# A change to a kernel

A Trainium2 kernel in raw Bass. Each change is traced through the code before it is run; then its result is given, and at the end why.

## The inputs

From the reference program:

~~~python
kernel_name = 'mk_gnn_resnorm_d4_gnn_r8_1d918b'
~~~

The reference program's inputs, by name, type and shape:

~~~text
x: float32 [12500, 64]
src: int32 [200000]
dst: int32 [200000]
edge_attr_32: float32 [200000, 32]
edge_type_16: int32 [200000]
L0_gnn_W1: float32 [64, 256]
L0_gnn_b1: float32 [256]
L0_gnn_W2: float32 [256, 64]
L0_gnn_b2: float32 [64]
L1_gnn_mW1: float32 [160, 128]
L1_gnn_mb1: float32 [128]
L1_gnn_mW2: float32 [128, 64]
L1_gnn_mb2: float32 [64]
L1_gnn_uW1: float32 [128, 128]
L1_gnn_ub1: float32 [128]
L1_gnn_uW2: float32 [128, 64]
L1_gnn_ub2: float32 [64]
L2_gnn_Wl1: float32 [64, 128]
L2_gnn_Wr1: float32 [64, 128]
L2_gnn_b1: float32 [128]
L2_gnn_gamma1: float32 [128]
L2_gnn_beta1: float32 [128]
L2_gnn_Wl2: float32 [128, 64]
L2_gnn_Wr2: float32 [128, 64]
L2_gnn_b2: float32 [64]
L3_gnn_weight: float32 [16, 64, 64]
~~~

## The kernel

This version passes the check below. Parts that the changes do not touch are left out, as marked.

~~~python
from contextlib import ExitStack
import concourse.bass as bass
from concourse import mybir
from concourse.alu_op_type import AluOpType as ALU
F32 = mybir.dt.float32
I32 = mybir.dt.int32
I16 = mybir.dt.int16
ACT = mybir.ActivationFunctionType
AX = mybir.AxisListType
N = 12500
E = 200000
D = 64
H = 128
DE = 32
R = 16
P = 128
GROUP = 8
SUPER = GROUP * P
SLOTS = 4
SUPERS = -(-E // (SUPER * SLOTS)) * SLOTS
TURNS = SUPERS // SLOTS
CHUNKS = SUPERS * GROUP
UNIT = 250
HALF = UNIT // 2
UNITS = N // UNIT
WIN = P - DE
NPAD = N + P + 44
LAYERS = 5
LN_EPS = 1e-5
# ... lines 30 to 36 stand in the diff
               uW1, ub1, uW2, ub2, Wl1, Wr1, sb1, gamma, beta, Wl2, Wr2, sb2, Wrel, out):
    ctx = ExitStack()
    with ctx:
        def sb(name, shape, dt=F32):
            return ctx.enter_context(nc.sbuf_tensor(name, shape, dt))
# ... lines 42 to 50 left out
        dst_rows = dram("dst_rows", [1, (SUPERS + 2) * SUPER], I16)
        X = sb("X", [P, 2 * UNITS, D + 1])
        AGG = sb("AGG", [P, NPAD])
        HT = sb("HT", [P, N])
        INV = sb("INV", [P, 2 * UNITS])
        SRC = sb("SRC", [P, CHUNKS + SLOTS * GROUP], I32)
        IDX3 = sb("IDX3", [P, CHUNKS + SLOTS * GROUP], I32)
        DREL = sb("DREL", [P, SUPERS + 1, GROUP])
        FIRST = sb("FIRST", [P, SUPERS + 2])
        FIRSTP = sb("FIRSTP", [P, SUPERS + 2])
        FIRST_I = sb("FIRST_I", [1, SUPERS + 2], I32)
# ... lines 62 to 65 left out
        OH = sb("OH", [P, 2, GROUP, WIN])
        DCUR = sb("DCUR", [P, GROUP])
        FCUR = sb("FCUR", [P, 1])
        MIXT = HT[:, 0:2 * SUPER].rearrange("p (b e) -> p b e", b=2)
        o = 2 * SUPER
        MIXW = HT[:, o:o + 2 * H].rearrange("p (b n) -> p b n", b=2)
        o += 2 * H
        MOREW = HT[0:WIN, o:o + H]
# ... lines 74 to 76 left out
        DROW = HT[0:WIN, o:o + SUPER].bitcast(I16).rearrange("p (b e) -> p b e", b=2)
# ... lines 78 to 86 left out
        IOTA = sb("IOTA", [P, P])
        PIOTA = sb("PIOTA", [P, 1])
        IDENT = sb("IDENT", [P, P])
        ONES = sb("ONES", [P, HALF])
        ZERO = sb("ZERO", [P, UNIT])
# ... lines 92 to 113 left out
        Z = sb("Z", [P, UNIT])
        XU = sb("XU", [P, 2, D + 1])
        IU = sb("IU", [P, 2])
        XT = sb("XT", [D + 1, UNIT])
        POS = sb("POS", [P, 2 * UNIT])
        NEG = sb("NEG", [P, 2 * UNIT])
        HB = POS[:, 0:UNIT]
        Y = sb("Y", [P, 2, H])
        Y2 = sb("Y2", [P, 2, H])
        XS = sb("XS", [P, 2, D])
        ST6 = sb("ST6", [P, 2, 6])
        MV = sb("MV", [P, 2, 2])
# ... lines 126 to 128 left out
        RS = sb("RS", [P, 2])
        STG = sb("STG", [P, 2, R * D])
        GH = STG[:, 0, 0:2 * H].rearrange("p (a c) -> p a c", a=2)
        MM = STG[:, 0, 0:2 * SUPERS]
        MR = STG[:, 1, 0:2 * SUPERS]
        BST = sb("BST", [P, UNITS, 6])
        BMV = sb("BMV", [P, 2])
        BT = sb("BT", [P, 4])
# ... lines 137 to 143 stand in the diff
        PH = [pb("PH0", [P, SUPER]), pb("PH1", [P, SUPER])]
        PAG = [pb("PAG0", [P, 512]), pb("PAG1", [P, 512])]
# ... lines 146 to 151 stand in the diff
        x_loaded = sem("x_loaded")
        loaded = sem("loaded")
# ... lines 154 to 156 left out
        prep = sem("prep")
# ... lines 158 to 164 left out
        added = sem("added")
        pool_go, act_go, dve_go = sem("pool_go"), sem("act_go"), sem("dve_go")
# ... lines 167 to 171 left out
        hotT_ready = sem("hotT_ready")
# ... lines 173 to 178 left out
        staged = [sem(f"staged{p}") for p in range(LAYERS)]
        cleared = [sem(f"cleared{p}") for p in range(LAYERS)]
# ... lines 181 to 185 left out
        x_kept = [sem(f"x_kept{p}") for p in range(LAYERS)]
# ... lines 187 to 189 left out
        l0_hidden, l0_pos, l0_neg = sem("l0_hidden"), sem("l0_pos"), sem("l0_neg")
        l0_exp, l0_elu = sem("l0_exp"), sem("l0_elu")
# ... lines 192 to 195 left out
        l2_flipped, l2_kept, l2_stats = sem("l2_flipped"), sem("l2_kept"), sem("l2_stats")
        bn_step, bn_var, bn_root, bn_ready = sem("bn_step"), sem("bn_var"), sem("bn_root"), sem("bn_ready")
# ... lines 198 to 216 left out
        def within(at):
            return nc.s_assert_within(at, 0, N)
# ... lines 219 to 240 left out
        def _(sp):
            for h in range(SLOTS):
                sp.dma_start(IDXB[:, h, :], src_c[:, h * GROUP:(h + 1) * GROUP]).then_inc(idx_staged[h], 16)
            sp.dma_start(DI, dst_c).then_inc(x_in, 16)
            sp.dma_start(SRC[:, 0:CHUNKS], src_c).then_inc(src_in, 16)
            sp.dma_start(AGG[0:D, 0:N], xT).then_inc(loaded, 16)
# ... lines 247 to 250 left out
            sp.dma_start(near_tab[N:N + P, :], ZERO[:, 0:H]).then_inc(rows_out, 16)
            sp.dma_start(near_tab[N + P:NPAD, :], ZERO[0:NPAD - N - P, 0:H]).then_inc(rows_out, 16)
            sp.wait_ge(prep, ROWS_READY)
            sp.dma_start(dst_rows[0, 0:SUPERS * SUPER].rearrange("(p c) -> p c", p=P), DST16).then_inc(rows_out, 16)
            sp.dma_start(dst_rows[0, SUPERS * SUPER:].rearrange("(p c) -> p c", p=P),
                         ZERO[:, 0:GROUP].bitcast(I16)).then_inc(rows_out, 16)
            def stream(s, b):
                w0 = sp.value_load(FIRST_I[0:1, bass.ds(s, 1)], min_val=0, max_val=N)
                sp.dma_start(MIXT[WIN:P, b, :], efT[:, bass.ds(s * SUPER, SUPER)]).then_inc(ef_in[b], 16)
                sp.dma_start(DROW[:, b, :], dst_rows[:, bass.ds(s * SUPER, SUPER)].to_broadcast([WIN, SUPER]))\
                  .then_inc(ef_in[b], 16)
                sp.dma_start(MIXW[0:WIN, b, :], near_tab[bass.ds(w0, WIN), :]).then_inc(ef_in[b], 16)
                n = sp.value_load(WINS_I[0:1, bass.ds(s, 1)], min_val=1, max_val=P + 4)
                with sp.If(n > 1):
# ... lines 265 to 270 left out
                    sp.sem_inc(sp_go, 1)
# ... lines 272 to 275 left out
            for p in range(LAYERS):
                numbers = IDX3 if p == 4 else SRC
                if p == 4:
                    sp.wait_ge(prep, TABLES_READY)
                for h in range(SLOTS if p else 0):
                    sp.wait_ge(gathered[h], 16 * GROUP * TURNS * p)
                    sp.wait_ge(idx_staged[h], 16 * (TURNS + 1) * p)
                    sp.dma_start(IDXB[:, h, :], numbers[:, h * GROUP:(h + 1) * GROUP]).then_inc(idx_staged[h], 16)
                if p == 1:
                    sp.wait_ge(rows_out, ROWS_OUT)
                    sp.wait_ge(prep, TABLES_READY)
# ... lines 287 to 289 left out
                with sp.Fori(0, TURNS) as i:
                    for h in range(SLOTS):
                        sp.wait_ge(gathered[h], slot_gathered(p, i))
                        sp.sem_inc(sp_go, 1)
                        sp.dma_start(IDXB[:, h, :], numbers[:, bass.ds(i * (SLOTS * GROUP) + (SLOTS + h) * GROUP, GROUP)])\
                          .then_inc(idx_staged[h], 16)
                        if p == 1:
                            sp.wait_ge(pre_done, i * SLOTS + (h + 2))
                            sp.sem_inc(sp_go, 1)
# ... lines 299 to 303 left out
        def _(pool):
# ... lines 305 to 310 left out
            def gathers(p, i, h):
# ... lines 312 to 314 left out
                else:
                    pool.wait_ge(summed, i * SLOTS + (SUPERS * p + h + 1))
                pool.sem_inc(pool_go, 1)
                for j in range(GROUP):
                    pool.indirect_dma_start(
                        out=G[:, h, j, 0:tabs[p].shape[1]], out_offset=None, in_=tabs[p],
                        in_offset=bass.IndirectOffsetOnAxis(ap=IDXB[:, h, j:j + 1], axis=0),
                    ).then_inc(gathered[h], 16)
            tabs = [x, far_tab, x2_tab, h_tab, rel_tab]
            for p in range(LAYERS):
# ... lines 325 to 333 left out
                if p == 0:
                    for h in range(SLOTS):
                        gathers(0, 0, h)
                        if h == 0:
                            pool.wait_ge(prep, SPANS_READY)
                            nc.gpsimd.partition_all_reduce(MR, MM, P, RMAX).then_inc(spans_out, 1)
                    start = 1
                with pool.Fori(start, TURNS) as i:
                    for h in range(SLOTS):
# ... lines 343 to 348 stand in the diff
            def flip_copy(p, u):
                m = D + 1 if p == 1 else D
                act.wait_ge(flipped[p], u + 1)
                nc.scalar.activation(XT[0:m, :], PT[0:m, :], ACT.Copy).then_inc(flip_copied[p], 1)
            def tile_free(p, u):
# ... lines 354 to 366 stand in the diff
                    flip_copy(0, u)
                    tile_free(0, u)
                    act.wait_ge(l0_maps, u + 1)
                    nc.scalar.activation(STG[0:HALF, :, 0:2 * H], NA[0:HALF, :].rearrange("p (a c) -> p a c", a=2),
                                         ACT.Copy).then_inc(l0_maps_copied, 1)
                    act.wait_ge(l0_maps_copied, u + 1)
# ... lines 373 to 378 stand in the diff
                    act.wait_ge(l1_hidden, u + 1)
                    nc.scalar.activation(POS[:, 0:UNIT], NA[:, 0:UNIT], ACT.Relu, bias=ub1c[:, 0:1])\
                        .then_inc(l1_relu, 1)
                if stage == 3:
                    root(1, u)
# ... lines 384 to 389 stand in the diff
                    act.wait_ge(l2_products, u + 1)
                    for a in range(2):
                        last = nc.scalar.activation(Y2[0:HALF, a, :], NA[0:HALF, a * H:(a + 1) * H], ACT.Copy,
                                                    scale=IU[0:HALF, a:a + 1])
                    last.then_inc(l2_scaled, 1)
                    root(2, u)
                if stage == 3:
                    act.wait_ge(h_ready, u + 1)
                    act.dma_start(rows_of(h_tab, u), GH[0:HALF, :, :]).then_inc(stored[2], 16)
                    act.wait_ge(l2_flipped, u + 1)
                    act.sem_inc(act_go, 1)
# ... lines 401 to 406 stand in the diff
                    act.wait_ge(l3_products, u + 1)
                    for a in range(2):
                        last = nc.scalar.activation(Y2[0:HALF, a, 0:D], NB[0:HALF, a * D:(a + 1) * D], ACT.Copy,
                                                    scale=IU[0:HALF, a:a + 1])
                    last.then_inc(l3_scaled, 1)
# ... lines 412 to 415 left out
                if stage == 3:
                    flip_copy(3, u)
                    tile_free(3, u)
                    for a in range(2):
                        for k in (2 * a, 2 * a + 1):
                            c = slice(k % 2 * 512, k % 2 * 512 + 512)
                            act.wait_ge(l3_map, u * 4 + (k + 1))
                            nc.scalar.activation(STG[0:HALF, a, c], PH[a][0:HALF, c], ACT.Copy)\
                                .then_inc(l3_map_copied, 1)
                        act.wait_ge(l3_map_copied, u * 4 + (2 * a + 2))
# ... lines 426 to 431 stand in the diff
                    act.wait_ge(x_new[4], u + 1)
                    act.dma_start(rows_of(out, u), XS[0:HALF, :, :]).then_inc(stored[4], 16)
# ... lines 434 to 437 left out
            for p in range(LAYERS):
                act.sem_inc(stored[p], STORE[p])
            act.wait_ge(zero_ready, 1)
            nc.scalar.copy(AGG[D:P, 0:N].rearrange("p (u n) -> p u n", n=UNIT),
                           ZERO[D:P, :].unsqueeze(1).to_broadcast([P - D, UNITS, UNIT])).then_inc(agg_zero, 1)
            nc.scalar.copy(AGG[:, N:NPAD], ZERO[:, 0:NPAD - N]).then_inc(agg_zero, 1)
            act.wait_ge(loaded, ALL_LOADED)
# ... lines 445 to 451 stand in the diff
                    act.wait_ge(bn_ready, 1)
                    act.wait_ge(stored[2], all_stored(2))
                with act.Fori(0, TURNS) as i:
                    turn_units = units_of_turn(act, i)
                    for h in range(SLOTS):
                        if p == 1:
                            act.wait_ge(mixed, i * SLOTS + (SLOTS + h + 1))
                            nc.scalar.activation(HID[:, h % 2, :], HID[:, h % 2, :], ACT.Relu).then_inc(relu_done, 1)
# ... lines 460 to 467 stand in the diff
        @block.vector
        def _(dve):
            step = [0]
            def link(ins):
                step[0] += 1
                ins.then_inc(prep, 1)
                dve.wait_ge(prep, step[0])
# ... lines 475 to 477 left out
            nc.vector.memset(ZERO[:, :], 0.0).then_inc(zero_ready, 1)
            dve.wait_ge(x_in, 16)
            link(nc.vector.tensor_copy(DF, DI))
            DFv = DF.rearrange("p (s j) -> p s j", j=GROUP)
            link(nc.vector.tensor_reduce(MM[:, 0:SUPERS], DFv, AX.X, ALU.max))
            link(nc.vector.tensor_reduce(MR[:, 0:SUPERS], DFv, AX.X, ALU.min))
            link(nc.vector.tensor_scalar_mul(MM[:, SUPERS:], MR[:, 0:SUPERS], -1.0))
            link(nc.vector.memset(FIRST[:, SUPERS:], 0.0))
# ... lines 486 to 491 stand in the diff
            link(nc.vector.tensor_scalar(FIRSTP[:, :], FIRST[:, :], PIOTA[:, 0:1], None, ALU.add))
            link(nc.vector.tensor_copy(FIRST_I[:, :], FIRST[0:1, :]))
            link(nc.vector.tensor_tensor(DREL[:, 0:SUPERS, :], DFv,
                                         FIRST[:, 0:SUPERS].unsqueeze(2).to_broadcast([P, SUPERS, GROUP]),
                                         ALU.subtract))
            link(nc.vector.tensor_copy(DREL[:, SUPERS, :], DREL[:, 0, :]))
            assert WIN == 3 * 32 and N // 32 < 512
            link(nc.vector.tensor_tensor(FA[:, 0, 0:SUPERS], MR[0:1, 0:SUPERS], FIRST[0:1, 0:SUPERS], ALU.subtract))
            wins = WINS_I[:, 0:SUPERS]
            link(nc.vector.tensor_copy(wins, FA[:, 0, 0:SUPERS]))
            link(nc.vector.tensor_single_scalar(wins, wins, 5, ALU.logical_shift_right))
            link(nc.vector.tensor_scalar(wins, wins, 171.0, None, ALU.mult))
            link(nc.vector.tensor_single_scalar(wins, wins, 9, ALU.logical_shift_right))
            link(nc.vector.tensor_scalar(wins, wins, 1.0, None, ALU.add))
            link(nc.vector.memset(FA[:, :, :], float(N)))
            link(nc.vector.tensor_reduce(FA[:, 0, 0:TURNS], FIRST[0:1, 0:SUPERS].rearrange("p (i h) -> p i h", h=SLOTS),
                                         AX.X, ALU.min))
            a = 0
            for k in (1, 2, 4, 8, 16, 32):
                link(nc.vector.tensor_tensor(FA[:, 1 - a, 0:TURNS], FA[:, a, 0:TURNS], FA[:, a, k:k + TURNS], ALU.min))
                a = 1 - a
            link(nc.vector.tensor_scalar(FA[:, 1 - a, 0:TURNS], FA[:, a, 0:TURNS], -(UNIT - 1) / 2, 1.0 / UNIT,
                                         ALU.add, ALU.mult))
            link(nc.vector.tensor_scalar_max(FA[:, a, 0:TURNS], FA[:, 1 - a, 0:TURNS], 0.0))
            link(nc.vector.tensor_copy(DONE_I[:, 1:], FA[:, a, 0:TURNS]))
            link(nc.vector.memset(DONE_I[:, 0:2], 0))
            dve.wait_ge(rows_in, 16)
            link(nc.vector.tensor_copy(DST16, T1))
            assert step[0] == ROWS_READY, step[0]
            dve.wait_ge(products, 1)
            link(nc.vector.tensor_copy(mu[:, :], NA[:, 0:H]))
            link(nc.vector.tensor_copy(u1[D:D + 1, :], NB[0:1, 0:H]))
            dve.wait_ge(agg_zero, 2)
            dve.sem_inc(mixed, SLOTS)
# ... lines 526 to 538 stand in the diff
            far = dve.alloc_register("dve_far")
            steps = dve.alloc_register("dve_steps")
            more = dve.alloc_register("dve_more")
            for reg in (far, steps, more):
                dve.reg_mov(reg, 0)
            def far_link(ins):
                ins.then_inc(far_step, 1)
                dve.reg_add(steps, steps, 1)
                dve.wait_ge(far_step, dve.snap(steps))
                dve.sem_inc(dve_go, 1)
            def add_window(b, m, at):
                dst = AGG[0:m, bass.ds(at, WIN)]
                return nc.vector.tensor_tensor(dst, dst, PAG[b][0:m, 0:WIN], ALU.add)
            def add_super(p, s, h, m):
                b = h % 2
                w0 = dve.value_load(FIRST_I[0:1, bass.ds(s, 1)], min_val=0, max_val=N)
                n = dve.value_load(WINS_I[0:1, bass.ds(s, 1)], min_val=1, max_val=P + 4)
                dve.wait_ge(summed, s + (SUPERS * p + SLOTS + 1))
                dve.wait_ge(added, s + (SUPERS * p + 2))
                add_window(b, m, w0).then_inc(added, 1)
            def far_super(p, s, h, m):
                b = h % 2
                n = dve.value_load(WINS_I[0:1, bass.ds(s, 1)], min_val=1, max_val=P + 4)
                with dve.If(n > 1):
                    w0 = dve.value_load(FIRST_I[0:1, bass.ds(s, 1)], min_val=0, max_val=N)
                    dve.wait_ge(added, s + (SUPERS * p + 2))
                    far_link(nc.vector.tensor_scalar(DCUR[:, :], targets(s), 0.0, None, ALU.add))
                    with dve.Fori(1, n) as it:
                        far_link(nc.vector.tensor_scalar(DCUR[:, :], DCUR[:, :], -float(WIN), None, ALU.add))
                        one_hot(b, DCUR[:, :]).then_inc(far_hot, 1)
                        dve.reg_add(far, far, 1)
                        dve.wait_ge(far_summed, dve.snap(far))
                        far_link(add_window(b, m, within(w0 + it * WIN)))
                    one_hot(b, targets(s)).then_inc(far_hot, 1)
            def hot_T(t, b, uses, first=False):
                dve.wait_ge(ef_in[b], uses * 48)
# ... lines 575 to 582 stand in the diff
                    dve.wait_ge(pre_done, t + 2)
                    far_link(nc.vector.tensor_scalar(FCUR[:, :], FIRSTP[:, bass.ds(t, 1)], 0.0, None, ALU.add))
                    with dve.Fori(1, n) as it:
                        dve.reg_add(more, more, 1)
                        dve.wait_ge(more_done, dve.snap(more))
                        far_link(nc.vector.tensor_scalar(FCUR[:, :], FCUR[:, :], float(WIN), None, ALU.add))
                        nc.vector.tensor_scalar(MIXT[0:WIN, b, :], DROW[:, b, :], FCUR[0:WIN, 0:1], None,
                                                ALU.is_equal).then_inc(more_hot, 1)
                    dve.wait_ge(more_done, dve.snap(dve.snap(more) + 1))
                    dve.sem_inc(dve_go, 1)
            def move(dst, src_):
                return nc.vector.tensor_scalar(dst, src_, 1.0, None, ALU.mult)
            def steps_of(p, u, before=0):
                count = [before]
                def run(*instructions):
                    count[0] += 1
                    instructions[-1].then_inc(chain[p], 1)
                    dve.wait_ge(chain[p], u * CHAIN[p] + count[0])
# ... lines 601 to 616 stand in the diff
                dve.sem_inc(dve_go, 1)
                run(nc.vector.bn_aggr(MV[0:HALF, 0, :], ST6[0:HALF, 0, :]),
                    nc.vector.bn_aggr(MV[0:HALF, 1, :], ST6[0:HALF, 1, :]))
                nc.vector.tensor_scalar(VE[0:HALF, :], MV[0:HALF, :, 1], LN_EPS, None, ALU.add).then_inc(var_ready[p], 1)
# ... lines 621 to 624 left out
                for a_ in range(2):
                    last = nc.vector.tensor_scalar(XS[0:HALF, a_, :], Y[0:HALF, a_, 0:D], MV[0:HALF, a_, 0:1],
                                                   RS[0:HALF, a_:a_ + 1], ALU.subtract, ALU.mult)
                last.then_inc(x_new[p], 1)
                if p < 4:
                    dve.wait_ge(x_new[p], u + 1)
                    move(X[0:HALF, bass.ds(u * 2, 2), 0:D], XS[0:HALF, :, :]).then_inc(x_kept[p], 1)
            def inverse_norm(p, u, run, w, n, k):
                y = Y[0:HALF, :, 0:w]
                run(nc.vector.tensor_tensor(Y2[0:HALF, :, 0:w], y, y, ALU.mult))
                run(nc.vector.tensor_reduce(SS[0:HALF, :], Y2[0:HALF, :, 0:w], AX.X, ALU.add))
                nc.vector.tensor_scalar(VE[0:HALF, :], SS[0:HALF, :], NORM_FLOOR_SQ, None, ALU.max)\
                  .then_inc(var_ready[p], 1)
                dve.wait_ge(root_ready[p], u * n + (k + 1))
                run(nc.vector.reciprocal(RS[0:HALF, :], SQ[0:HALF, :]))
# ... lines 640 to 648 stand in the diff
                    for a_ in range(2):
                        last = nc.vector.tensor_scalar(NEG[:, a_ * UNIT:(a_ + 1) * UNIT],
                                                       NA[:, a_ * UNIT:(a_ + 1) * UNIT],
                                                       b1c[:, a_:a_ + 1], 0.0, ALU.add, ALU.min)
                    last.then_inc(l0_neg, 1)
                    degree = NB[0:HALF, 508:510]
                    move(X[0:HALF, bass.ds(u * 2, 2), D], degree)
                    run(nc.vector.tensor_scalar(IU[0:HALF, :], degree, 1.0, None, ALU.max))
                    run(nc.vector.reciprocal(SS[0:HALF, :], IU[0:HALF, :]))
# ... lines 658 to 664 stand in the diff
                    dve.wait_ge(y_ready[0], u + 1)
                    run(nc.vector.tensor_tensor(Y[0:HALF, :, 0:D], halves(NB[0:HALF, 0:2 * D]), XU[0:HALF, :, 0:D],
                                                ALU.add))
# ... lines 668 to 675 stand in the diff
                    run(nc.vector.tensor_tensor(Y[0:HALF, :, 0:D], halves(NB[0:HALF, 0:2 * D]), XU[0:HALF, :, 0:D],
                                                ALU.add))
# ... lines 678 to 685 stand in the diff
                    run(nc.vector.tensor_tensor(Y[0:HALF, :, :], halves(NB[0:HALF, 0:2 * H], H), Y2[0:HALF, :, :],
                                                ALU.add))
                    inverse_norm(2, u, run, H, 1, 0)
                    for a_ in range(2):
                        last = nc.vector.tensor_scalar(Y2[0:HALF, a_, :], Y[0:HALF, a_, :], RS[0:HALF, a_:a_ + 1],
                                                       None, ALU.mult)
                    last.then_inc(l2_normed, 1)
# ... lines 693 to 699 stand in the diff
                    dve.wait_ge(l2_kept, u + 1)
                    dve.sem_inc(dve_go, 1)
                    nc.vector.bn_stats(BST[:, bass.ds(u, 1), :].rearrange("p a c -> p (a c)"), NA[:, 0:UNIT])\
                      .then_inc(l2_stats, 1)
            def batch_norm():
                dve.wait_ge(l2_stats, UNITS)
                nc.vector.bn_aggr(BMV[:, :], BST[:, :, :].rearrange("p u c -> p (u c)")).then_inc(bn_step, 1)
                dve.wait_ge(bn_step, 1)
                nc.vector.tensor_scalar(BT[:, 0:1], BMV[:, 1:2], BN_EPS, None, ALU.add).then_inc(bn_var, 1)
                dve.wait_ge(bn_root, 1)
                nc.vector.reciprocal(BT[:, 2:3], BT[:, 1:2]).then_inc(bn_step, 1)
                dve.wait_ge(bn_step, 2)
                nc.vector.tensor_tensor(BSC[:, :], BT[:, 2:3], gam[:, :], ALU.mult).then_inc(bn_step, 1)
                dve.wait_ge(bn_step, 3)
                nc.vector.tensor_tensor(BT[:, 3:4], BMV[:, 0:1], BSC[:, :], ALU.mult).then_inc(bn_step, 1)
                nc.vector.tensor_tensor(BC[:, 0:1], BMV[:, 0:1], gam[:, :], ALU.mult).then_inc(bn_step, 1)
                nc.vector.tensor_tensor(BC[:, 1:2], BT[:, 1:2], bet[:, :], ALU.mult).then_inc(bn_step, 1)
                dve.wait_ge(bn_step, 6)
                nc.vector.tensor_tensor(BC[:, 2:3], BC[:, 1:2], BC[:, 0:1], ALU.subtract).then_inc(bn_step, 1)
# ... lines 719 to 738 stand in the diff
                    run(nc.vector.tensor_tensor(Y[0:HALF, :, 0:D], halves(NA[0:HALF, 0:2 * D]), Y2[0:HALF, :, 0:D],
                                                ALU.add))
                    add_normed(run, 0)
                    dve.sem_inc(dve_go, 1)
                if stage == 2:
                    run, done = steps_of(3, u, 5)
                    add_normed(run, 1)
# ... lines 746 to 753 stand in the diff
                    run(nc.vector.tensor_tensor(Y[0:HALF, :, 0:D], halves(NB[0:HALF, 0:2 * D]), XU[0:HALF, :, 0:D],
                                                ALU.add))
                    layer_norm(4, u, run)
                    done()
            node = [node0, node1, node2, node3, node4]
            for p in range(LAYERS):
# ... lines 760 to 767 stand in the diff
                    more_hot_T(0, 0)
                with dve.Fori(0, TURNS) as i:
                    turn_units = units_of_turn(dve, i)
                    for h in range(SLOTS):
                        if p == 1:
# ... lines 773 to 775 left out
                            nc.vector.tensor_tensor(HID[:, h % 2, :], PH[h % 2][:, :],
                                                    G[:, h, :, :].rearrange("p j c -> p (j c)"), ALU.add)\
                              .then_inc(mixed, 1)
                        if p == 3:
                            shift(p, i, h)
                        if h:
                            add_super(p, i * SLOTS + (h - 1), h - 1, m)
                        else:
                            with dve.If(i > 0):
                                add_super(p, nc.s_assert_within(i * SLOTS - 1, 0, SUPERS - 1), SLOTS - 1, m)
                        far_super(p, i * SLOTS + h, h, m)
# ... lines 787 to 795 stand in the diff
                dve.wait_ge(added, SUPERS * (p + 1) + 2)
                units(dve, left, UNITS, node[p])
                if p == 2:
                    batch_norm()
        @block.tensor
        def _(pe):
            def mm(dst, lhsT, rhs, start=True, stop=True):
                return nc.tensor.matmul(dst, lhsT, rhs, start=start, stop=stop, skip_group_check=True)
            def with_bias(dst, lhsT, rhs, bias):
                mm(dst, lhsT, rhs, stop=False)
                return mm(dst, ONES[0:1, 0:HALF], bias, start=False)
            def half(a):
                return slice(a * HALF, (a + 1) * HALF)
            pe.sem_inc(more_done, 1)
            pe.sem_inc(pre_done, 1)
            pe.wait_ge(loaded, ALL_LOADED)
            mm(NA[:, 0:H], mw2T[:, :], uw1b[:, :])
            mm(NB[0:1, 0:H], mb2c[:, :], uw1b[:, :]).then_inc(products, 1)
            pe.wait_ge(prep, PREP_READY)
            pe.sem_inc(pe_go, 1)
            far = pe.alloc_register("pe_far")
            more = pe.alloc_register("pe_more")
            for reg in (far, more):
                pe.reg_mov(reg, 0)
            def sum_window(p, h, m):
                msg = HID[:, h % 2, :].rearrange("p (j c) -> p j c", j=GROUP) if p == 1 else G[:, h, :, :]
                for j in range(GROUP):
                    last = mm(PAG[h % 2][0:m, 0:WIN], msg[:, j, 0:m], OH[:, h % 2, j, :], j == 0, j == GROUP - 1)
                return last
            def sum_super(p, i, h, n, m):
                pe.wait_ge(onehot_ready, i * SLOTS + (SUPERS * p + h + 1))
                pe.wait_ge(added, i * SLOTS + (SUPERS * p + h + 1))
                if p == 1:
                    pe.wait_ge(relu_done, i * SLOTS + (h + 1))
                elif p == 3:
                    pe.wait_ge(bn_relu, i * SLOTS + (h + 1))
                else:
                    pe.wait_ge(gathered[h], i * (16 * GROUP) + 16 * GROUP * (TURNS * p + 1))
                with pe.If(n > 1):
                    with pe.Fori(1, n) as it:
# ... lines 836 to 840 left out
                    pe.sem_inc(pe_go, 1)
                sum_window(p, h, m).then_inc(summed, 1)
            def pre(t, b, uses, first=False):
                n = pe.value_load(WINS_I[0:1, bass.ds(t, 1)], min_val=1, max_val=P + 4)
                pe.wait_ge(ef_in[b], uses * 48)
                pe.wait_ge(hotT_ready, t + 1)
                if not first:
                    pe.wait_ge(mixed, t + (SLOTS - 1))
                pe.sem_inc(pe_go, 1)
                for j in range(GROUP):
                    c = slice(j * P, (j + 1) * P)
                    last = mm(PH[b][:, c], MIXT[:, b, c], MIXW[:, b, :], j % 4 == 0, j % 4 == 3)
                last.then_inc(pre_done, 1)
                with pe.If(n > 1):
                    with pe.Fori(1, n) as it:
# ... lines 856 to 860 left out
                        for j in range(GROUP):
                            c = slice(j * P, (j + 1) * P)
                            last = mm(PH[b][:, c], MIXT[0:WIN, b, c], MOREW, False, j % 4 == 3)
                        last.then_inc(more_done, 1)
            def flip(p, tile, m):
                for a in range(2):
                    last = mm(PT[0:m, half(a)], tile[0:HALF, a, 0:m], IDENT[0:HALF, 0:HALF])
                last.then_inc(flipped[p], 1)
            def node0(u, stage):
                if stage == 1:
                    pe.wait_ge(staged[0], u + 1)
                    for a in range(2):
                        mm(NA[:, a * UNIT:(a + 1) * UNIT], w1[:, a * H:(a + 1) * H], Z[0:D, :])
                        last = mm(NB[0:HALF, 508 + a:509 + a], Z[D:D + 1, half(a)], ONES[D:D + 1, 0:1])
                    last.then_inc(l0_hidden, 1)
                if stage == 2:
                    pe.wait_ge(l0_elu, u + 1)
                    for a in range(2):
                        dst = NB[0:HALF, a * D:(a + 1) * D]
                        mm(dst, NEG[:, half(a)], w2[:, 0, :], stop=False)
                        mm(dst, NEG[:, UNIT + a * HALF:UNIT + (a + 1) * HALF], w2[:, 1, :], False, False)
                        last = mm(dst, ONES[0:1, 0:HALF], b2r, False)
                    last.then_inc(y_ready[0], 1)
                if stage == 3:
# ... lines 885 to 887 left out
                    for a in range(2):
                        last = with_bias(NA[0:HALF, a * 2 * H:(a + 1) * 2 * H], XT[0:D, half(a)], wfn[:, :], mb1r)
                    last.then_inc(l0_maps, 1)
                    pe.wait_ge(l0_maps_copied, u + 1)
                    pe.sem_inc(pe_go, 1)
            def node1(u, stage):
                if stage == 1:
                    pe.wait_ge(staged[1], u + 1)
                    flip(1, XU, D + 1)
                if stage == 2:
                    pe.wait_ge(flip_copied[1], u + 1)
                    mm(NA[:, 0:UNIT], u1[:, :], XT[:, :], stop=False)
                    mm(NA[:, 0:UNIT], mu[:, :], Z[:, :], False).then_inc(l1_hidden, 1)
                if stage == 3:
                    pe.wait_ge(l1_relu, u + 1)
                    for a in range(2):
                        last = with_bias(NB[0:HALF, a * D:(a + 1) * D], POS[:, half(a)], uw2[:, :], ub2r)
                    last.then_inc(y_ready[1], 1)
            def node2(u, stage):
                if stage == 1:
                    pe.wait_ge(staged[2], u + 1)
                    flip(2, XU, D)
                if stage == 2:
                    pe.wait_ge(flip_copied[2], u + 1)
                    for a in range(2):
                        mm(NA[0:HALF, a * H:(a + 1) * H], Z[0:D, half(a)], wl1[:, :])
                        last = with_bias(NB[0:HALF, a * H:(a + 1) * H], XT[0:D, half(a)], wr1[:, :], sb1r)
                    last.then_inc(l2_products, 1)
                if stage == 3:
                    pe.wait_ge(l2_normed, u + 1)
                    for a in range(2):
                        last = mm(NA[:, half(a)], Y2[0:HALF, a, :], IDENT[0:HALF, 0:HALF])
                    last.then_inc(l2_flipped, 1)
            def batch_norm_row():
                pe.wait_ge(bn_ready, 1)
                mm(NA[:, 0:H], BC[:, 2:3].to_broadcast([P, P]), IDENT[:, :]).then_inc(bn_rows, 1)
            def node3(u, stage):
                if stage == 1:
                    pe.wait_ge(staged[3], u + 1)
                    pe.wait_ge(l3_hot, u + 1)
                    for a in range(2):
                        mm(NB[0:HALF, a * D:(a + 1) * D], Z[:, half(a)], wl2[:, :])
                        last = with_bias(NA[0:HALF, a * D:(a + 1) * D], HB[:, half(a)], wr2[:, :], sb2r)
                    last.then_inc(l3_products, 1)
                if stage == 3:
# ... lines 933 to 935 left out
                    for k in range(4):
                        c = slice(k % 2 * 512, k % 2 * 512 + 512)
                        mm(PH[k // 2][0:HALF, c], XT[0:D, half(k // 2)], wrel[:, c]).then_inc(l3_map, 1)
            def node4(u, stage):
                if stage == 1:
                    pe.wait_ge(staged[4], u + 1)
                    for a in range(2):
                        last = mm(NB[0:HALF, a * D:(a + 1) * D], Z[0:D, half(a)], IDENT[0:D, 0:D])
                    last.then_inc(y_ready[4], 1)
# ... lines 945 to 998 left out
~~~

## The check

Each version is built for the chip and then run in the instruction-level simulator with its race detector on. The run must end, and the outputs must be finite and agree with the reference within bounds. A version can fail by a data race, a semaphore race, a deadlock, NaN or inf, wrong values, a read of memory that it has not written, or a refusal by the build. The simulator fills memory that was never written with NaN and refuses most reads of bytes that still belong to an earlier tile. The race detector takes semaphore waits and drains, with what follows from them, as order. Queue order serves between TensorE's matmuls and transposes, except in the row-tile case below; on another engine it does not order a compute instruction's write after an earlier compute instruction's read, whatever the distance. It also counts as data races, when nothing orders them, two engines on one PSUM bank and 32-partition quadrant, reads included; two matmuls from different row tiles of one tiling mode into one bank and quadrant; and two Pool instructions in which different Q7 cores both read or both write the same 16 partitions, the cores being counted from each operand's start partition. A wait on an engine's compute instruction covers its earlier compute instructions. Most reads of SBUF or PSUM bytes last written under another tensor's name are refused, padding included.

## Change 1, to the kernel above

~~~diff
--- before.py
+++ after.py
@@ -30,7 +30,7 @@
 BN_EPS = 1e-5
 NORM_FLOOR_SQ = 1e-24
 RMAX = bass.bass_isa.ReduceOp.max
-SPANS_READY, ROWS_READY, PREP_READY, TABLES_READY = 5, 31, 33, 35
+SPANS_READY, ROWS_READY, PREP_READY, TABLES_READY = 5, 33, 35, 38
 ROWS_OUT = 4 * 16
 CHAIN = [6, 4, 4, 12, 4]
 def gnn_kernel(nc, x, xT, src_c, dst_c, dst_r, type_c, efT, W1, b1, W2, b2, mW1, mb1, mW2T, mb2,
@@ -137,7 +137,6 @@
         BSC = sb("BSC", [P, 1])
         BSH = sb("BSH", [P, 1])
         BC = sb("BC", [P, 3])
-        CROW = sb("CROW", [P, H])
         GROW = sb("GROW", [P, H])
         def pb(name, shape):
             return ctx.enter_context(nc.psum_tensor(name, shape, F32))
@@ -146,6 +145,10 @@
         NA = pb("NA", [P, 512])
         NB = pb("NB", [P, 512])
         PT = NB[:, 256:256 + UNIT]
+        IOTA_P = PAG[0][:, P:P + WIN]
+        PIOTA_P = PAG[0][:, P + WIN:P + WIN + 1]
+        CROW_P = PAG[0][:, 2 * P:2 * P + H]
+        GROW_P = PAG[0][:, 2 * P + H:2 * P + 2 * H]
         x_in = sem("x_in")
         src_in = sem("src_in")
         rows_in = sem("rows_in")
@@ -343,6 +346,17 @@
                         gathers(p, i, h)
         @block.scalar
         def _(act):
+            def copy(dst, src_):
+                return nc.scalar.activation(dst, src_, ACT.Copy)
+            def fetch(p, u, m):
+                copy(Z[0:m, :], AGG[0:m, bass.ds(u * UNIT, UNIT)])
+                if p in (2, 3):
+                    copy(IU[0:HALF, :], INV[0:HALF, bass.ds(u * 2, 2)])
+                last = copy(XU[0:HALF, :, :] if p else XU[0:HALF, :, 0:D],
+                            X[0:HALF, bass.ds(u * 2, 2), :] if p else X[0:HALF, bass.ds(u * 2, 2), 0:D])
+                last.then_inc(staged[p], 1)
+                act.wait_ge(staged[p], u + 1)
+                copy(AGG[:, bass.ds(u * UNIT, UNIT)], ZERO[:, :]).then_inc(cleared[p], 1)
             def root(p, u, n=1, k=0):
                 act.wait_ge(var_ready[p], u * n + (k + 1))
                 nc.scalar.activation(SQ[0:HALF, :], VE[0:HALF, :], ACT.Sqrt).then_inc(root_ready[p], 1)
@@ -354,13 +368,16 @@
                 act.wait_ge(stored[p], u * STORE[p] + STORE[p])
                 act.sem_inc(act_go, 1)
             def node0(u, stage):
+                if stage == 0:
+                    fetch(0, u, D + 1)
                 if stage == 1:
                     act.wait_ge(l0_neg, u + 1)
                     for a in range(2):
                         last = nc.scalar.activation(POS[:, a * UNIT:(a + 1) * UNIT], NA[:, a * UNIT:(a + 1) * UNIT],
                                                     ACT.Relu, bias=b1c[:, a:a + 1])
                     last.then_inc(l0_pos, 1)
-                    nc.scalar.activation(NEG[:, :], NEG[:, :], ACT.Exp).then_inc(l0_exp, 1)
+                    act.wait_ge(l0_pos, u + 1)
+                    nc.scalar.activation(NA[:, 0:2 * UNIT], NEG[:, :], ACT.Exp).then_inc(l0_exp, 1)
                 if stage == 2:
                     root(0, u)
                 if stage == 3:
@@ -373,6 +390,8 @@
                     act.dma_start(rows_of(far_tab, u), STG[0:HALF, :, 0:H]).then_inc(stored[0], 16)
                     act.dma_start(rows_of(near_tab, u), STG[0:HALF, :, H:2 * H]).then_inc(stored[0], 16)
             def node1(u, stage):
+                if stage == 0:
+                    fetch(1, u, H)
                 if stage == 1:
                     flip_copy(1, u)
                 if stage == 2:
@@ -384,6 +403,8 @@
                     act.wait_ge(x_new[1], u + 1)
                     act.dma_start(rows_of(x2_tab, u), XS[0:HALF, :, :]).then_inc(stored[1], 16)
             def node2(u, stage):
+                if stage == 0:
+                    fetch(2, u, D)
                 if stage == 1:
                     flip_copy(2, u)
                 if stage == 2:
@@ -401,6 +422,7 @@
                     nc.scalar.activation(HT[:, bass.ds(u * UNIT, UNIT)], NA[:, 0:UNIT], ACT.Copy).then_inc(l2_kept, 1)
             def node3(u, stage):
                 if stage == 0:
+                    fetch(3, u, H)
                     nc.scalar.activation(HB, HT[:, bass.ds(u * UNIT, UNIT)], ACT.Relu,
                                          bias=BSH[:, 0:1], scale=BSC[:, 0:1]).then_inc(l3_hot, 1)
                 if stage == 1:
@@ -426,6 +448,8 @@
                         act.dma_start(rel_tab[bass.ds(u * (UNIT * R) + a * (HALF * R), HALF * R), :]
                                       .rearrange("(p r) d -> p (r d)", r=R), STG[0:HALF, a, :]).then_inc(stored[3], 16)
             def node4(u, stage):
+                if stage == 0:
+                    fetch(4, u, D)
                 if stage == 2:
                     root(4, u)
                 if stage == 3:
@@ -445,7 +469,10 @@
             act.dma_start(X[0:HALF, :, 0:D], x.rearrange("(a p) c -> p a c", p=HALF)).then_inc(x_loaded, 16)
             act.wait_ge(prep, TABLES_READY)
             act.sem_inc(act_go, 1)
+            act.wait_ge(x_loaded, 16)
             for p in range(LAYERS):
+                if p and p != 3:
+                    act.wait_ge(x_kept[p - 1], UNITS)
                 if p == 2:
                     act.wait_ge(ef_in[1], 48 * (SUPERS // 2 + 1))
                 if p == 3:
@@ -460,8 +487,12 @@
                         if p == 3:
                             act.wait_ge(bn_shifted, i * SLOTS + (h + 1))
                             nc.scalar.activation(G[:, h, :, :], G[:, h, :, :], ACT.Relu).then_inc(bn_relu, 1)
+                        if h == 0:
+                            act.wait_ge(added, i * SLOTS + (SUPERS * p + 2))
+                            act.sem_inc(act_go, 1)
                         stage_of_turn(act, turn_units, node[p], h)
                 left = first_left(act)
+                act.wait_ge(added, SUPERS * (p + 1) + 2)
                 units(act, left, UNITS, node[p])
                 if p == 2:
                     batch_norm_root()
@@ -486,6 +517,8 @@
             assert step[0] == SPANS_READY
             dve.wait_ge(const_pool, 4)
             link(nc.vector.tensor_scalar(IDENT[:, :], IOTA[:, :], PIOTA[:, 0:1], None, ALU.is_equal))
+            link(nc.vector.tensor_copy(IOTA_P, IOTA[:, 0:WIN]))
+            link(nc.vector.tensor_copy(PIOTA_P, PIOTA[:, :]))
             dve.wait_ge(spans_out, 1)
             link(nc.vector.memset(WINS_I[:, SUPERS:], 1))
             link(nc.vector.tensor_scalar_mul(FIRST[:, 0:SUPERS], MR[:, SUPERS:], -1.0))
@@ -526,13 +559,14 @@
             dve.sem_inc(added, 2)
             assert step[0] == PREP_READY, step[0]
             def one_hot(b, d):
-                return nc.vector.tensor_tensor(OH[:, b, :, :], IOTA[:, 0:WIN].unsqueeze(1).to_broadcast([P, GROUP, WIN]),
+                return nc.vector.tensor_tensor(OH[:, b, :, :], IOTA_P.unsqueeze(1).to_broadcast([P, GROUP, WIN]),
                                                d.unsqueeze(2).to_broadcast([P, GROUP, WIN]), ALU.is_equal)
             def targets(s):
                 return DREL[:, bass.ds(s, 1), :].rearrange("p a j -> p (a j)")
             one_hot(0, targets(0)).then_inc(onehot_ready, 1)
             dve.wait_ge(src_in, 16)
             dve.wait_ge(loaded, ALL_LOADED)
+            link(nc.vector.tensor_copy(GROW_P, GROW[:, :]))
             link(nc.vector.tensor_scalar(DI, SRC[:, 0:CHUNKS], float(R), None, ALU.mult))
             link(nc.vector.tensor_tensor(IDX3[:, 0:CHUNKS], IDX3[:, 0:CHUNKS], DI, ALU.add))
             assert step[0] == TABLES_READY, step[0]
@@ -575,8 +609,9 @@
                 if not first:
                     dve.wait_ge(pre_done, t)
                 dve.sem_inc(dve_go, 1)
-                nc.vector.tensor_scalar(MIXT[0:WIN, b, :], DROW[:, b, :], FIRSTP[0:WIN, bass.ds(t, 1)], None,
-                                        ALU.is_equal).then_inc(hotT_ready, 1)
+                nc.vector.scalar_tensor_tensor(MIXT[0:WIN, b, :], DROW[:, b, :], FIRST[0:WIN, bass.ds(t, 1)],
+                                               PIOTA_P[0:WIN, :].to_broadcast([WIN, SUPER]),
+                                               ALU.subtract, ALU.is_equal).then_inc(hotT_ready, 1)
             def more_hot_T(t, b):
                 n = dve.value_load(WINS_I[0:1, bass.ds(t, 1)], min_val=1, max_val=P + 4)
                 with dve.If(n > 1):
@@ -601,16 +636,6 @@
                 def done():
                     assert count[0] == CHAIN[p], (p, count[0])
                 return run, done
-            def fetch(p, u, m):
-                move(Z[0:m, :], AGG[0:m, bass.ds(u * UNIT, UNIT)])
-                if p in (2, 3):
-                    move(IU[0:HALF, :], INV[0:HALF, bass.ds(u * 2, 2)])
-                last = move(XU[0:HALF, :, :] if p else XU[0:HALF, :, 0:D],
-                            X[0:HALF, bass.ds(u * 2, 2), :] if p else X[0:HALF, bass.ds(u * 2, 2), 0:D])
-                last.then_inc(staged[p], 1)
-                dve.wait_ge(staged[p], u + 1)
-                nc.vector.tensor_scalar(AGG[:, bass.ds(u * UNIT, UNIT)], ZERO[:, :], 0.0, None, ALU.add)\
-                  .then_inc(cleared[p], 1)
             def layer_norm(p, u, run, n=1, k=0):
                 run(nc.vector.bn_stats(ST6[0:HALF, 0, :], Y[0:HALF, 0, 0:D]),
                     nc.vector.bn_stats(ST6[0:HALF, 1, :], Y[0:HALF, 1, 0:D]))
@@ -640,9 +665,6 @@
             def halves(t, w=D):
                 return t.rearrange("p (a c) -> p a c", c=w)
             def node0(u, stage):
-                if stage == 0:
-                    dve.wait_ge(x_loaded, 16)
-                    fetch(0, u, D + 1)
                 if stage == 1:
                     run, done = steps_of(0, u)
                     dve.wait_ge(l0_hidden, u + 1)
@@ -658,7 +680,7 @@
                     move(INV[0:HALF, bass.ds(u * 2, 2)], SS[0:HALF, :])
                     dve.wait_ge(l0_pos, u + 1)
                     dve.wait_ge(l0_exp, u + 1)
-                    nc.vector.scalar_tensor_tensor(NEG[:, :], NEG[:, :], -1.0, POS[:, :], ALU.add, ALU.add)\
+                    nc.vector.scalar_tensor_tensor(NEG[:, :], NA[:, 0:2 * UNIT], -1.0, POS[:, :], ALU.add, ALU.add)\
                       .then_inc(l0_elu, 1)
                 if stage == 2:
                     run, done = steps_of(0, u, 2)
@@ -668,8 +690,6 @@
                     layer_norm(0, u, run)
                     done()
             def node1(u, stage):
-                if stage == 0:
-                    fetch(1, u, H)
                 if stage == 3:
                     run, done = steps_of(1, u)
                     dve.wait_ge(y_ready[1], u + 1)
@@ -678,8 +698,6 @@
                     layer_norm(1, u, run)
                     done()
             def node2(u, stage):
-                if stage == 0:
-                    fetch(2, u, D)
                 if stage == 2:
                     run, done = steps_of(2, u)
                     dve.wait_ge(l2_scaled, u + 1)
@@ -693,7 +711,7 @@
                     dve.wait_ge(l2_normed, u + 1)
                     dve.wait_ge(stored[2], u * STORE[2] + STORE[2])
                     nc.vector.tensor_tensor(GH[0:HALF, :, :], Y2[0:HALF, :, :],
-                                            GROW[0:HALF, :].unsqueeze(1).to_broadcast([HALF, 2, H]), ALU.mult)\
+                                            GROW_P[0:HALF, :].unsqueeze(1).to_broadcast([HALF, 2, H]), ALU.mult)\
                       .then_inc(h_ready, 1)
                     done()
                 if stage == 3:
@@ -719,20 +737,18 @@
                 nc.vector.tensor_scalar(wl2[:, :], wl2[:, :], BT[:, 2:3], None, ALU.mult).then_inc(bn_step, 1)
                 nc.vector.tensor_tensor(BSH[:, :], bet[:, :], BT[:, 3:4], ALU.subtract).then_inc(bn_ready, 1)
                 dve.wait_ge(bn_rows, 1)
-                move(CROW[:, :], NA[:, 0:H]).then_inc(bn_step, 1)
+                move(CROW_P, NA[:, 0:H]).then_inc(bn_step, 1)
                 dve.wait_ge(bn_step, 9)
             def shift(p, i, h):
                 rows_ = G[:, h, :, :]
                 dve.wait_ge(gathered[h], slot_gathered(p, i))
-                nc.vector.tensor_tensor(rows_, rows_, CROW[:, :].unsqueeze(1).to_broadcast([P, GROUP, H]), ALU.add)\
+                nc.vector.tensor_tensor(rows_, rows_, CROW_P.unsqueeze(1).to_broadcast([P, GROUP, H]), ALU.add)\
                   .then_inc(bn_shifted, 1)
             def node3(u, stage):
                 def add_normed(run, k):
                     inverse_norm(3, u, run, D, 3, k)
                     run(*[nc.vector.scalar_tensor_tensor(Y[0:HALF, a_, 0:D], Y[0:HALF, a_, 0:D], RS[0:HALF, a_:a_ + 1],
                                                          XU[0:HALF, a_, 0:D], ALU.mult, ALU.add) for a_ in range(2)])
-                if stage == 0:
-                    fetch(3, u, H)
                 if stage == 1:
                     run, done = steps_of(3, u)
                     dve.wait_ge(l3_scaled, u + 1)
@@ -746,8 +762,6 @@
                     layer_norm(3, u, run, 3, 2)
                     done()
             def node4(u, stage):
-                if stage == 0:
-                    fetch(4, u, D)
                 if stage == 2:
                     run, done = steps_of(4, u)
                     dve.wait_ge(y_ready[4], u + 1)
@@ -760,8 +774,6 @@
                 m = (D + 1, H, D, H, D)[p]
                 if p:
                     dve.wait_ge(cleared[p - 1], UNITS)
-                    if p != 3:
-                        dve.wait_ge(x_kept[p - 1], UNITS)
                     dve.sem_inc(dve_go, 1)
                 if p == 1:
                     hot_T(0, 0, 1, first=True)
@@ -787,9 +799,6 @@
                         one_hot((h + 1) % 2, targets(i * SLOTS + (h + 1))).then_inc(onehot_ready, 1)
                         if p == 1:
                             more_hot_T(i * SLOTS + (h + 1), (h + 1) % 2)
-                        if h == 0:
-                            dve.wait_ge(added, i * SLOTS + (SUPERS * p + 2))
-                            dve.sem_inc(dve_go, 1)
                         stage_of_turn(dve, turn_units, node[p], h)
                 left = first_left(dve)
                 add_super(p, SUPERS - 1, SLOTS - 1, m)
~~~

### Trace

1. The hunks, in order.
 - The constants become ROWS_READY 33, PREP_READY 35 and TABLES_READY 38.
 - `CROW` leaves SBUF.
 - Four views of PSUM tensor `PAG0` appear: `IOTA_P` (columns 128 to 223), `PIOTA_P` (224), `CROW_P` (256 to 383), `GROW_P` (384 to 511).
 - ScalarE gets `copy` and `fetch`, which touch Z, IU, XU, AGG, `staged` and `cleared`. Stage 0 of each node on ScalarE now calls `fetch`.
 - node0 on ScalarE waits `l0_pos`, then writes Exp into `NA[:, 0:2 * UNIT]`.
 - ScalarE gains waits on `x_loaded`, `x_kept` and `added`. VectorE loses its copies of these.
 - VectorE gains three `link` copies, of IOTA, PIOTA and GROW.
 - `one_hot` reads `IOTA_P`. `hot_T` becomes a `scalar_tensor_tensor` with `PIOTA_P`.
 - The l0 ELU reads NA. `GH` reads `GROW_P`. `batch_norm` writes `CROW_P` and `shift` reads it.

2. Prep counts. The two copies after IDENT come after `assert step[0] == SPANS_READY` and before ROWS_READY, so 31 becomes 33. PREP is still two links later, at 35. From there GROW, DI and IDX3 give 38. The asserts agree.

3. Operand legality. The Trainium skill allows VectorE at most one tensor input from PSUM, with 4-byte writes.
 - `one_hot`: PSUM plus SBUF d.
 - `hot_T`: DROW and FIRST in SBUF, PIOTA_P in PSUM.
 - `GH`, `shift` and the ELU: one PSUM input each.
 All PSUM writes are F32. ScalarE may write NA. The views end at column 511, inside one bank. Legal.

4. Do matmuls into PAG0 destroy the constants? `sum_window` writes `PAG[h % 2][0:m, 0:WIN]`, columns 0 to 95, with `start` on j == 0. The skill says that flag clears written bits, not data, and bytes outside the output keep their values. Columns 128 and up survive, and VectorE reads ignore the bits. Values stay right.

5. Does anything keep PE out of bank PAG0 while VectorE reads the constants? VectorE's loop body for super s is `add_super(s - 1)`, `far_super(s)`, then `one_hot((h + 1) % 2, targets(i * SLOTS + (h + 1))).then_inc(onehot_ready, 1)`, that is, the one-hot for s + 1. PE's `sum_super` for s waits on:
 - `onehot_ready` at SUPERS * p + s + 1. The first one-hot is issued before the loop and super s's in the previous trip, so this is met before the one-hot of s + 1 starts.
 - `added` at SUPERS * p + s + 1. With `dve.sem_inc(added, 2)` at the start, that means super s - 2 has been added.
 - the gathers of s (p = 0).

6. Trips by hand at p = 0.
 - s = 0: PE needs onehot_ready 1, added 1 (starts at 2) and gathered[0] 128. It then writes PAG[0]. VectorE in trip h = 0 skips `add_super` because `i > 0` is false, and issues `one_hot(1, targets(1))`, reading PAG0 columns 128 to 223 on all 128 partitions. No wait in VectorE's path needs summed super 0.
 - s = 1: PE writes PAG[1], a different bank. VectorE runs add_super(0), waiting for summed 5, then reads IOTA_P in PAG0 for super 2. PE cannot enter super 2 before onehot_ready 3. This trip is safe.
 - s = 2: PE needs onehot_ready 3 (from trip 1) and added 3 (super 0 added). Both precede VectorE's add_super(1). VectorE then waits summed 6, super 1 only, adds PAG[1], and issues the one-hot for super 3, reading PAG0. PE's eight matmuls for super 2 into PAG0 are neither before nor after that read.
 - A middle trip, s = 100, follows the s = 2 pattern: PE needs onehot_ready 101 and added 101, while VectorE's one-hot for 101 waits only for summed of super 99.
 - The last even super, SUPERS - 2, follows it too.

7. Could the far path supply an order? In `far_super`, `far_summed` is waited only under `dve.If(n > 1)`, and it covers extra windows, not the final `sum_window(p, h, m).then_inc(summed, 1)`. After that branch another `one_hot(b, targets(s)).then_inc(far_hot, 1)` reads PAG0. With n = 1 there is no wait at all. No order comes from here.

8. Could the quadrants differ? PE's output at p = 0 has m = 65, covering quadrants 0 to 2. The read of IOTA_P spans all four. The skill says a TensorE write and a VectorE read in one bank and quadrant collide even at disjoint columns, and the check counts that as a data race. The old IOTA lay in SBUF, so the alternation of PAG0 and PAG1 used to suffice.

9. The GROW copy: `one_hot(0, targets(0)).then_inc(onehot_ready, 1)` comes before `link(nc.vector.tensor_copy(GROW_P, GROW[:, :]))`. PE has PREP_READY and may begin super 0 on printed waits alone while this write goes into bank PAG0. PE's loop head is left out, so this one is only possible. `hot_T` and `shift` read PAG0 in the same loop in later layers and add similar exposures.

10. The moved fetch. ScalarE waits `added` at i * SLOTS + SUPERS * p + 2, which means all supers below i * 4 are added; VectorE issues the last of these at its own h = 0. For p = 1 and p = 3, the relu of super i * 4 precedes this wait, and the awaited super needs only earlier relus. No cycle shows. `act.wait_ge(x_loaded, 16)` and the `x_kept` waits cover X. Z is rewritten only after stage 3 of the previous unit, whose waits follow PE's reads (through `l0_neg`, `l2_products`, `x_new`). The next layer on VectorE waits `cleared` at UNITS, which ScalarE now increments. These close.

11. Exp into NA: ScalarE waits `l0_neg`, whose VectorE instruction was the last to read NA, and its own `l0_pos` covers the Relu reads. VectorE reads NA after `l0_exp`. PE writes NA again only in stage 3, after `l0_elu` and the layer-norm chain. Closed.

12. `hot_T` algebra: DROW - FIRST == partition equals DROW == FIRST + partition, in exact small integers. Closed.

13. Weighing: steps 5 to 8 give an unordered PE write and VectorE read in PAG0's bank at every even super, from the first layer on. Nothing earlier stops the build or hangs the run. The forecast is a data race by PSUM bank conflict between `sum_window` into PAG[0] and `one_hot` reading `IOTA_P`.

Verdict before the run: it fails with a data race (chance of passing: 4 in 100).

### Result

The version failed with a data race.

~~~text
PsumBankConflict: PSUM bank conflict (core 0): PE WRITE(PAG0) and the earlier DVE WRITE(PAG0) both use PSUM bank 4, partitions 0-31, and nothing orders them: the earlier instruction is DVE instruction #41 and engine PE is only synchronized with DVE instructions through #40.
Prior Instruction I-2944 : DVE TensorCopy wait:S[loaded]>=448 out=[dt.float32@PAG0_set+384:[[512, 128], [1, 128]]] in=[dt.float32@GROW_set:[[128, 128], [1, 128]]]  update:S[prep]++1
Current Instruction I-7134 :  PE Matmult out=[dt.float32@PAG0_set:[[512, 65], [1, 96]]] in=[dt.float32@OH_set:[[1536, 128], [1, 96]], dt.float32@G_set:[[4096, 128], [1, 65]]] start_tensor_calc=True stop_tensor_calc=False tile_size=(128, 128) tile_position=(0, 0) 
~~~

## Trying a fix

Step 9 found this pair: DVE #41 copies `GROW` to `PAG0` column 384, PE's `sum_window` writes bank 4, and PE's knowledge ends at #40. Constants keep PAG0; windows need one other bank, serialised by `added`. The fetch move likewise unorders `bn_stats` before layer 2's next `NA` matmul.

~~~diff
--- before.py
+++ after.py
@@ -583,5 +583,5 @@
             def add_window(b, m, at):
                 dst = AGG[0:m, bass.ds(at, WIN)]
-                return nc.vector.tensor_tensor(dst, dst, PAG[b][0:m, 0:WIN], ALU.add)
+                return nc.vector.tensor_tensor(dst, dst, PAG[1][0:m, 0:WIN], ALU.add)
             def add_super(p, s, h, m):
                 b = h % 2
@@ -830,9 +830,9 @@
                 msg = HID[:, h % 2, :].rearrange("p (j c) -> p j c", j=GROUP) if p == 1 else G[:, h, :, :]
                 for j in range(GROUP):
-                    last = mm(PAG[h % 2][0:m, 0:WIN], msg[:, j, 0:m], OH[:, h % 2, j, :], j == 0, j == GROUP - 1)
+                    last = mm(PAG[1][0:m, 0:WIN], msg[:, j, 0:m], OH[:, h % 2, j, :], j == 0, j == GROUP - 1)
                 return last
             def sum_super(p, i, h, n, m):
                 pe.wait_ge(onehot_ready, i * SLOTS + (SUPERS * p + h + 1))
-                pe.wait_ge(added, i * SLOTS + (SUPERS * p + h + 1))
+                pe.wait_ge(added, i * SLOTS + (SUPERS * p + h + 2))
                 if p == 1:
                     pe.wait_ge(relu_done, i * SLOTS + (h + 1))
@@ -919,4 +919,5 @@
                 if stage == 2:
                     pe.wait_ge(flip_copied[2], u + 1)
+                    pe.wait_ge(l2_stats, u)
                     for a in range(2):
                         mm(NA[0:HALF, a * H:(a + 1) * H], Z[0:D, half(a)], wl1[:, :])
~~~

PAG0 is then touched by VectorE alone. In PAG1, PE starts super s only after super s - 1 is added, and VectorE reads after `summed`. Initial `added` 2 admits super 0. The far path already needs this order, so a deadlock is unlikely. The `l2_stats` wait orders leftover units. The left-out PE loop and other orders that VectorE's fetch once gave remain the risk. Chance of passing: 77 in 100.

The patched version passed the check.

The run confirms that the patched version passes the check; it was not run on a chip. The patch cures the fault: by the printed lines only VectorE uses `PAG0`. It gives up filling one super's window while the previous is added. The `l2_stats` wait was not tested alone. That the far path already needs the new order rests on left-out PE lines.

## Why change 1 failed

Deciding rule: one bank and quadrant, two engines, nothing ordering them (check, message and the Trainium skill's PSUM page). The skill page measures the collision raising an error with corrupted accesses, so a run on the chip would be harmed if the two overlap. In the earlier passing kernel `IOTA`, `GROW` and `CROW` lay in SBUF, which protected these accesses.

The trace in hindsight. Step 9 named the reported pair but called it "only possible" because PE's loop head is left out; the message settles that nothing orders it. Step 13 instead ranked the `IOTA_P` read first. Steps 5 to 8 use the same mechanism on a later pair that the message does not report. Step 1's "VectorE loses its copies of these" goes too far: VectorE keeps `dve.wait_ge(added, SUPERS * (p + 1) + 2)` after the loop. Step 7 puts `one_hot(b, targets(s)).then_inc(far_hot, 1)` "after that branch", but it stands inside `with dve.If(n > 1):`, after the inner loop, so with n = 1 it does not run.

Step 11's "PE writes NA again only in stage 3" holds within one unit: in node0, stage 1 also writes NA, for the next unit. Step 10's "Z is rewritten only after stage 3 of the previous unit" is not shown by the printed code: ScalarE's `fetch` writes Z in stage 0, and its order after the previous unit's stage 3 rests on `stage_of_turn` and `units`, whose definitions are left out.

Step 10's "These close" misses an order that the move took away. With `fetch` on VectorE, PE's wait on `staged[2]` also covered the previous unit's `bn_stats` read of NA. With `fetch` on ScalarE, no wait printed in node2 orders PE's stage 2 write of NA after that read. Between units of different turns ScalarE's wait on `added` at `h == 0` can still supply the order; between units run back to back, in one turn or after the loop, no printed wait does. The patched version adds `pe.wait_ge(l2_stats, u)` there, which is separate from the reported fault and which the message did not report.

To carry over. When constants move into a PSUM bank that TensorE also writes, check that waits put every access to them, the set-up copy included, before or after each matmul into that bank and quadrant; disjoint columns of one bank and quadrant do not help. When work moves to another engine, check also which earlier instructions its semaphore used to cover.
